# Graph attention layer with per-node softmax, residual add and row normalisation

A Trainium2 kernel in raw Bass, and a series of changes to it. Each change is traced through the code, then its result is given.

The kernel first projects all node rows on the TensorEngine, stores sent and received rows to DRAM, and builds a plan that selects `blocks_path` or `tiles_path`. In `blocks_path` each engine runs its own `iterations` loop: some turns are peeled in Python, a `Fori` covers three blocks per trip, and a fixed tail follows. Sync loads indices, rows and `x` and stores `y_buf`; Pool gathers sent rows and does the last normalisation steps; ScalarE, TensorE and Vector compute scores, softmax weights and sums for staggered blocks. The attention result plus `x` goes into the single buffer `yx`, its statistics into `mv`, and the normalised rows into one of three `y_buf` slots. Ordering between engines is by explicit semaphores, with `y_free` starting at 3 credits and gaining one per finished store.

## The inputs

The reference program's inputs, by name, type and shape:

~~~text
x: float32 [12500, 256]
src: int32 [200000]
dst: int32 [200000]
L0_gnn_Wi: float32 [256, 8, 32]
L0_gnn_bi: float32 [8, 32]
L0_gnn_Wj: float32 [256, 8, 32]
L0_gnn_bj: float32 [8, 32]
L0_gnn_a_w: float32 [32]
L0_gnn_a_b: float32 []
~~~

## The kernel

This version passes the check below. Parts that the changes do not touch are left out, as marked.

~~~python
from contextlib import ExitStack
import concourse.bass as bass
from concourse import mybir
F32 = mybir.dt.float32
F32R = mybir.dt.float32r
I32 = mybir.dt.int32
ALU = mybir.AluOpType
ACT = mybir.ActivationFunctionType
P = 128
D = 256
HEADS = 8
HD = D // HEADS
TILES = 18
GROUP = 3
GROUPS = TILES // GROUP
COLS = GROUP * P
BLOCK_EDGES = TILES * P
FRAME = TILES + 2
ROW = D + HEADS
XBUFS = 4
BATCH = 3
BIG = 1.0e30
STEP = 2.0 ** 90
NO_NODE = 1 << 14
E_MAX = 1.0e9
EPS = 1e-5
class Block_:
    def __init__(self, u, c, blocks, least=0):
        self.u, self.c, self.blocks, self.least = u, c, blocks, least
        self.fixed = isinstance(u, int)
    def shift(self, d):
        return Block_(self.u, self.c + d, self.blocks, self.least)
    @property
    def exists(self):
        if not self.fixed:
            assert self.c >= -3 * self.least
            return True
        return 0 <= 3 * self.u + self.c < self.blocks
    @property
    def is_last(self):
        return self.fixed and 3 * self.u + self.c == self.blocks - 1
    @property
    def buf(self):
        return self.c % 3
    @property
    def index(self):
        return self.u * 3 + self.c
    def count(self, per_block, more=0):
        return self.u * (3 * per_block) + (self.c * per_block + more)
    def uses(self, per_use):
        return self.u * per_use + (self.c // 3 + 1) * per_use
    def positive(self, per_block, more=0):
        return (3 * self.least + self.c) * per_block + more > 0
def behind(i, g, lag):
    s = g - lag
    return i.shift(s // GROUPS), s % GROUPS
def gnn_program(nc, x, src, dst, wi, bi, wj, bj, aw, ab, out):
# ... lines 58 to 63 left out
    s_dram = nc.dram_tensor("sent_rows", [blocks * P, D], F32).ap()
    r_dram = nc.dram_tensor("received_rows", [blocks * P, 2 * D], F32).ap()
    srcp = nc.dram_tensor("src_padded", [n_edges + BLOCK_EDGES], I32).ap()
    dstp = nc.dram_tensor("dst_padded", [edge_tiles * P + BLOCK_EDGES], I32).ap()
    state = nc.dram_tensor("node_states", [(blocks + 1) * P, ROW + HEADS], F32).ap()
    ptr_dram = nc.dram_tensor("row_starts", [bounds], I32).ap()
    ctx = ExitStack()
    with ctx:
        def sb(name, shape, dt=F32):
            return ctx.enter_context(nc.sbuf_tensor(name, shape, dt))
        def sem(name):
            return ctx.enter_context(nc.semaphore(name))
# ... lines 76 to 169 left out
        z_ps = ctx.enter_context(nc.psum_tensor("z_ps", [P, 2, 2, 512], F32))
        pm = ctx.enter_context(nc.psum_tensor("pm", [P, 4, 512], F32))
# ... lines 172 to 181 left out
        def frame_flat(t, k):
            return t[:, k].rearrange("p h f -> p (h f)")
# ... lines 184 to 285 left out
        block = ctx.enter_context(nc.Block())
        def iterations(eng, body, first=-1, last=None, peeled=1):
            last = blocks + 3 if last is None else last
            turns = max((blocks - 2) // 3, peeled)
            for c in range(first, min(3 * peeled, last + 1)):
                body(Block_(0, c, blocks))
            if turns > peeled:
                with eng.Fori(peeled, turns) as u:
                    for c in range(3):
                        body(Block_(u, c, blocks, peeled))
            for c in range(3 * turns, last + 1):
                body(Block_(0, c, blocks))
        def projected_tiles(eng, body):
            turns = (blocks - 1) // XBUFS
            for a in range(XBUFS):
                body(0, a)
            if turns > 1:
                with eng.Fori(1, turns) as v:
                    for a in range(XBUFS):
                        body(v, a)
            for a in range(blocks - XBUFS * turns):
                body(turns, a)
        def past(v, a, n):
            return (XBUFS * v + a if isinstance(v, int) else XBUFS + a) >= n
        def stored(a):
            return 16 * -(-(blocks - a) // XBUFS)
        @block.sync
        def _(sp):
            sp.dma_start(firsts_i[0:1, :], dst.rearrange("(a e) -> a e", a=1)[:, 0:n_edges:P],
                         allow_slow_non_contiguous=True).then_inc(s_first, 16)
            for k in range(2):
                sp.dma_start(w_sb[:, k, 0:D], wi[k * P:(k + 1) * P, :]).then_inc(s_const, 16)
                sp.dma_start(w_sb[:, k, D:2 * D], wj[k * P:(k + 1) * P, :]).then_inc(s_const, 16)
            sp.dma_start(bias[:, 0:D], bi.broadcast_to([P, D])).then_inc(s_const, 16)
            sp.dma_start(bias[:, D:2 * D], bj.broadcast_to([P, D])).then_inc(s_const, 16)
            for g in range(P // HD):
                sp.dma_start(aw_sb[g * HD:(g + 1) * HD, :], aw).then_inc(s_const, 16)
            sp.dma_start(ab_sb[:, :], ab.broadcast_to([P, 1])).then_inc(s_const, 16)
            sp.dma_start(aw_row[:, :], aw.rearrange("c a -> a c").broadcast_to([P, HD])).then_inc(s_const, 16)
            sp.dma_start(srcp[0:n_edges], src).then_inc(s_pad, 16)
            sp.dma_start(dstp[0:n_edges], dst).then_inc(s_pad, 16)
# ... lines 327 to 332 left out
            def load_rows(v, a):
                rows = last_rows if isinstance(v, int) and XBUFS * v + a == blocks - 1 else P
                if past(v, a, XBUFS):
                    sp.wait_ge(s_xtr, v * XBUFS + (a - XBUFS + 1))
                    sp.sem_inc(sp_passed, 1)
                sp.dma_start(xt[0:rows, a, :], x[bass.ds(v * (XBUFS * P) + a * P, rows), :]).then_inc(s_xt[a], 16)
            def store_r(v, a):
                sp.wait_ge(s_rlo, v * XBUFS + (a + 1))
                sp.sem_inc(sp_passed, 1)
                sp.dma_start(r_dram[bass.ds(v * (XBUFS * P) + a * P, P), :],
                             rhl[:, a].bitcast(F32).rearrange("p a b -> p (a b)")).then_inc(s_r_out[a], 16)
            def project(v, a):
                load_rows(v, a)
                if past(v, a, XBUFS):
                    store_r(v - 1, a)
# ... lines 348 to 361 left out
            def blocks_path():
                sp.sem_inc(y_free, 3)
                def load(j):
                    old = j.shift(-3)
                    start = sp.value_load(starts[0:1, bass.ds(j.index, 1)], min_val=0, max_val=n_edges)
                    first_row = j.count(P)
                    if old.exists:
                        for g in range(GROUPS):
                            sp.wait_ge(gathered[old.buf][g], old.uses(16 * GROUP))
                        sp.sem_inc(sp_passed, 1)
                        sp.wait_ge(prepped, old.count(1, 1))
                        sp.sem_inc(sp_passed, 1)
                        sp.wait_ge(z_done, old.count(GROUPS, GROUPS))
                        sp.sem_inc(sp_passed, 1)
                    k = j.buf
                    sp.dma_start(src_i[:, k, :], srcp[bass.ds(start, BLOCK_EDGES)].rearrange(
                        "(p j) -> p j", j=TILES)).then_inc(src_in[k], 16)
                    sp.dma_start(dst_i[:, k, :], dstp[bass.ds(start, BLOCK_EDGES)].rearrange(
                        "(p j) -> p j", j=TILES)).then_inc(dst_in[k], 16)
                    sp.dma_start(r_buf[:, k].bitcast(F32).rearrange("p a b -> p (a b)"),
                                 r_dram[bass.ds(first_row, P), :]).then_inc(r_in[k], 16)
                def load_x(i):
                    old, k = i.shift(-3), i.buf
                    rows = last_rows if i.is_last else P
                    first_row = i.count(P)
                    if old.exists:
                        sp.wait_ge(yx_done, old.count(1, 1))
                        sp.sem_inc(sp_passed, 1)
                    sp.dma_start(x_buf[0:rows, k, :], x[bass.ds(first_row, rows), :]).then_inc(x_in[k], 16)
                def store_y(b):
                    rows = last_rows if b.is_last else P
                    first_row = b.count(P)
                    sp.wait_ge(y_done, b.count(1, 1))
                    sp.sem_inc(sp_passed, 1)
                    sp.dma_start(out[bass.ds(first_row, rows), :], y_buf[0:rows, b.buf, :]).then_inc(y_out, 16)
                    sp.wait_ge(y_out, b.count(16, 16))
                    sp.sem_inc(y_free, 1)
                load(Block_(0, 0, blocks))
                for a in range(XBUFS):
                    sp.wait_ge(s_r_out[a], stored(a))
                def body(i):
                    if i.shift(2).exists:
                        load(i.shift(2))
                    if i.exists:
                        load_x(i)
                    if i.shift(-3).exists:
                        store_y(i.shift(-3))
                iterations(sp, body)
            def tiles_path():
                for a in range(XBUFS):
                    sp.wait_ge(s_r_out[a], stored(a))
                sp.wait_ge(g_first_made, 1)
                with sp.Fori(0, blocks + 1) as b:
                    sp.dma_start(state[bass.ds(b * P, P), :], g_old[:, :]).then_inc(g_first_out, 16)
                with sp.Fori(0, edge_tiles) as t:
                    sp.wait_ge(g_tile_over, t + 1)
                    sp.sem_inc(sp_passed, 1)
                    sp.dma_start(g_src[:, :], srcp[bass.ds(t * P, P)].rearrange("(p a) -> p a", a=1)).then_inc(g_edges, 16)
                    sp.dma_start(g_dst[:, :], dstp[bass.ds(t * P, P)].rearrange("(p a) -> p a", a=1)).then_inc(g_edges, 16)
                sp.wait_ge(g_tile_over, edge_tiles + 1)
                def finish(b, rows):
                    sp.dma_start(g_old[:, :], state[bass.ds(b * P, P), :]).then_inc(g_rows_in, 16)
                    sp.dma_start(x_buf[0:rows, 0, :], x[bass.ds(b * P, rows), :]).then_inc(g_rows_in, 16)
                    sp.wait_ge(y_done, b + 1)
                    sp.sem_inc(sp_passed, 1)
                    sp.dma_start(out[bass.ds(b * P, rows), :], y_buf[0:rows, 0, :]).then_inc(y_out, 16)
                    sp.wait_ge(y_out, b * 16 + 16)
                    sp.sem_inc(sp_passed, 1)
                with sp.Fori(0, blocks - 1) as b:
                    finish(b, P)
                finish(blocks - 1, last_rows)
# ... lines 433 to 439 left out
        def _(pool):
# ... lines 441 to 459 left out
            ).then_inc(s_edge_row, 16)
            def store_s(v, a):
                pool.wait_ge(s_sr, v * XBUFS + (a + 1))
                pool.sem_inc(pool_passed, 1)
                pool.dma_start(s_dram[bass.ds(v * (XBUFS * P) + a * P, P), :],
                               sr[:, a, 0:D]).then_inc(s_s_out[a], 16)
            projected_tiles(pool, store_s)
            for a in range(XBUFS):
                pool.wait_ge(s_s_out[a], stored(a))
            def scale_rows(k, before):
                def step(n):
                    pool.wait_ge(newton, before * 5 + n)
                    pool.sem_inc(pool_passed, 1)
                pool.wait_ge(rs0_done, before + 1)
                pool.sem_inc(pool_passed, 1)
                pool.tensor_scalar(nt[:, 0:1], mv[:, 1:2], EPS, None, ALU.add).then_inc(newton, 1)
                step(1)
                pool.tensor_tensor(nt[:, 1:2], nt[:, 0:1], rs0[:, :], ALU.mult).then_inc(newton, 1)
                step(2)
                pool.tensor_tensor(nt[:, 2:3], nt[:, 1:2], rs0[:, :], ALU.mult).then_inc(newton, 1)
                step(3)
                pool.tensor_scalar(nt[:, 3:4], nt[:, 2:3], -0.5, 1.5, ALU.mult, ALU.add).then_inc(newton, 1)
                step(4)
                pool.tensor_tensor(rs1[:, :], nt[:, 3:4], rs0[:, :], ALU.mult).then_inc(newton, 1)
                step(5)
                pool.tensor_scalar(y_buf[:, k, :], yx[:, :], mv[:, 0:1], rs1[:, 0:1], ALU.subtract,
                                   ALU.mult).then_inc(y_done, 1)
            def blocks_path():
                def gather(j, g):
                    k, old = j.buf, j.shift(-3)
                    if old.exists:
                        pool.wait_ge(out_done, old.count(GROUPS, g + 1))
                        pool.sem_inc(pool_passed, 1)
                    for t in range(GROUP * g, GROUP * (g + 1)):
                        pool.indirect_dma_start(
                            out=s_buf[:, k, t, 0:D], out_offset=None, in_=s_dram,
                            in_offset=bass.IndirectOffsetOnAxis(ap=src_i[:, k, t:t + 1], axis=0),
                        ).then_inc(gathered[k][g], 16)
                def penalties(b):
                    pool.wait_ge(ends_done, b.count(1, 1))
                    pool.sem_inc(pool_passed, 1)
                    if b.positive(1):
                        pool.wait_ge(carry_done, b.count(1))
                        pool.sem_inc(pool_passed, 1)
                    for n in range(2):
                        pool.tensor_tensor(penf[:, n, 1:P], dts[:, 1, 0:P - 1], dts[:, 1 - n, 1:P], ALU.subtract)
                    for n in range(2):
                        last = pool.tensor_tensor(penb[:, n, 0:P - 1], dts[:, n, 0:P - 1], dts[:, 0, 1:P], ALU.subtract)
                    last.then_inc(pens_done, 1)
                def body(j):
                    if j.exists:
                        pool.wait_ge(src_in[j.buf], j.uses(16))
                        pool.sem_inc(pool_passed, 1)
                    for g in range(GROUPS):
                        if j.exists:
                            gather(j, g)
                        if g == 1 and j.shift(-2).exists:
                            penalties(j.shift(-2))
                        b = j.shift(-4)
                        if g == 3 and b.exists:
                            pool.wait_ge(y_free, b.count(1, 1))
                            pool.sem_inc(pool_passed, 1)
                            scale_rows(b.buf, b.count(1))
                iterations(pool, body, first=0, last=blocks + 3, peeled=2)
            def tiles_path():
                pool.wait_ge(g_first_out, 16 * (blocks + 1))
                pool.sem_inc(g_tile_over, 1)
                with pool.Fori(0, edge_tiles) as t:
                    pool.wait_ge(g_index, t + 1)
                    pool.sem_inc(pool_passed, 1)
                    for rows, table, index in ((g_sp[:, 0:D], s_dram, g_src), (g_r[:, :], r_dram, g_node),
                                               (g_old[:, :], state, g_row)):
                        pool.indirect_dma_start(
                            out=rows, out_offset=None, in_=table,
                            in_offset=bass.IndirectOffsetOnAxis(ap=index[:, 0:1], axis=0),
                        ).then_inc(g_gathered, 16)
                    pool.wait_ge(g_new_done, t + 1)
                    pool.sem_inc(pool_passed, 1)
                    pool.indirect_dma_start(
                        out=state, out_offset=bass.IndirectOffsetOnAxis(ap=g_row[:, 0:1], axis=0),
                        in_=g_new[:, :], in_offset=None,
                    ).then_inc(g_scattered, 16)
                    pool.wait_ge(g_scattered, t * 16 + 16)
                    pool.sem_inc(g_tile_over, 1)
                with pool.Fori(0, blocks) as b:
                    scale_rows(0, b)
            pool.wait_ge(s_plan, 1)
            plan_now = pool.value_load(plan[0:1, 0:1], min_val=0, max_val=1)
            with pool.If(plan_now == 0):
                blocks_path()
            with pool.Else():
                tiles_path()
        @block.scalar
        def _(act):
            act.preload_act_table_set("natural_log_exp_and_others")
# ... lines 555 to 562 left out
            def split_hi(v, a):
                act.wait_ge(s_sr, v * XBUFS + (a + 1))
                if past(v, a, XBUFS):
                    act.wait_ge(s_r_out[a % XBUFS], (v + a // XBUFS) * 16)
                act.activation(rhl[:, a % XBUFS, 0, :], sr[:, a % XBUFS, D:2 * D], ACT.Copy).then_inc(s_rhi, 1)
            projected_tiles(act, project)
            split_hi(0, blocks - 1)
            def blocks_path():
                def slot(i, g):
                    par = g % 2
                    if i.exists:
                        act.wait_ge(z_done, i.count(GROUPS, g + 1))
                        act.activation(e_buf[:, par], z_ps[:, par, :, 0:COLS], ACT.Exp).then_inc(exp_done, 1)
                    j, h = behind(i, g, 1)
                    if j.exists:
                        act.wait_ge(ln_done, j.count(GROUPS, h + 1))
                        for hf in range(2):
                            act.activation(e_buf[:, 1 - par, hf], e_buf[:, 1 - par, hf], ACT.Exp,
                                           scale=-1.0).then_inc(r_done, 1)
                    if i.exists:
                        act.wait_ge(cut_done, i.count(GROUPS, g + 1))
                        act.activation(e_buf[:, par], e_buf[:, par], ACT.Square, bias=1.0).then_inc(sq_done, 1)
                    b = i.shift(-1)
                    if g == GROUPS - 1 and b.exists:
                        act.wait_ge(diff_done, b.count(1, 1))
                        act.activation(s_buf[:, b.buf, :, D:ROW].rearrange("p j h -> p h j"), diff[:, :, :],
                                       ACT.Exp).then_inc(p_done, 1)
                    j, h = behind(i, g, -2)
                    if j.exists:
                        act.wait_ge(selT_tr, j.count(GROUPS, h + 1))
                        act.activation(selT[:, par, :], selT_ps, ACT.Copy).then_inc(selT_done, 1)
                    j, h = behind(i, g, 3)
                    if j.exists and h % BATCH == BATCH - 1:
                        w = h // BATCH
                        act.wait_ge(ltt_done, j.count(2, w + 1))
                        first = 1 + w * BATCH * GROUP
                        act.activation(
                            logit[:, j.buf, :, first:first + BATCH * GROUP].rearrange("p h (v t) -> p t v h", t=GROUP),
                            ltt_ps.rearrange("p (t q) -> p t q", t=GROUP)[:, :, 0:BATCH * HEADS].rearrange(
                                "p t (v h) -> p t v h", h=HEADS),
                            ACT.Identity, bias=ab_sb[:, 0:1]).then_inc(logit_done, 1)
                    b = i.shift(-1)
                    if b.exists and g == 1:
                        act.wait_ge(ends_tr, b.count(1, 1))
                        if b.positive(1):
                            act.wait_ge(pens_done, b.count(1))
                        act.activation(dts[:, :, :].rearrange("h a p -> h (a p)"), edge_first_ps,
                                       ACT.Copy).then_inc(ends_done, 1)
                    j, h = behind(i, g, 2)
                    if j.exists and h % BATCH == BATCH - 1:
                        w = h // BATCH
                        act.wait_ge(score_done, j.count(GROUPS, h + 1))
                        if j.positive(2, w):
                            act.wait_ge(ltt_done, j.count(2, w))
                        act.activation(lts[:, :], lt_ps, ACT.Copy).then_inc(lt_done, 1)
                    b = i.shift(-3)
                    if g == 3 and b.exists:
                        act.wait_ge(mv_done, b.count(1, 1))
                        act.activation(lnv[:, :], mv[:, 1:2], ACT.Ln, bias=eps_sb[:, 0:1]).then_inc(lnv_done, 1)
                    if i.exists:
                        act.wait_ge(sq_done, i.count(GROUPS, g + 1))
                        act.activation(e_buf[:, par], e_buf[:, par], ACT.Ln, bias=1.0).then_inc(ln_done, 1)
                    if g == 3 and b.exists:
                        act.wait_ge(lnv_done, b.count(1, 1))
                        act.activation(rs0[:, :], lnv[:, :], ACT.Exp, scale=-0.5).then_inc(rs0_done, 1)
                def body(i):
                    for g in range(GROUPS):
                        slot(i, g)
                iterations(act, body)
            def tiles_path():
                with act.Fori(0, edge_tiles) as t:
                    act.wait_ge(g_z_done, t + 1)
                    act.activation(g_e, g_z, ACT.Exp).then_inc(g_e_done, 1)
                    act.wait_ge(g_cut_done, t + 1)
                    act.activation(g_e, g_e, ACT.Square, bias=1.0).then_inc(g_q_step, 1)
                    act.wait_ge(g_q_step, t * 2 + 1)
                    act.activation(g_e, g_e, ACT.Ln, bias=1.0).then_inc(g_q_step, 1)
                    act.wait_ge(g_q_step, t * 2 + 2)
                    act.activation(g_e, g_e, ACT.Exp, scale=-1.0).then_inc(g_r_done, 1)
                    act.wait_ge(g_args_done, t + 1)
                    act.activation(g_sp[:, D:ROW], g_args[:, 0, :], ACT.Exp)
                    act.activation(g_fade[:, :], g_args[:, 1, :], ACT.Exp).then_inc(g_p_done, 1)
                def finish(b):
                    act.wait_ge(mv_done, b + 1)
                    act.activation(lnv[:, :], mv[:, 1:2], ACT.Ln, bias=eps_sb[:, 0:1]).then_inc(lnv_done, 1)
                    act.wait_ge(lnv_done, b + 1)
                    act.activation(rs0[:, :], lnv[:, :], ACT.Exp, scale=-0.5).then_inc(rs0_done, 1)
                with act.Fori(0, blocks) as b:
                    finish(b)
# ... lines 652 to 658 left out
        def _(pe):
# ... lines 660 to 666 left out
            def product(v, a):
                pe.wait_ge(s_xT, v * XBUFS + (a + 1))
                if past(v, a, 2):
                    pe.wait_ge(s_sr, v * XBUFS + (a - 1))
                for k in range(2):
                    last = pe.matmul(z_ps[:, a % 2, 1, :], xT[:, a % 2, k, :], w_sb[:, k, :], start=k == 0, stop=k == 1)
                last.then_inc(s_proj, 1)
# ... lines 674 to 689 left out
            def blocks_path():
                def slot(i, g):
# ... lines 692 to 759 left out
                    if j.exists:
# ... lines 761 to 766 left out
                        last.then_inc(out_done, 1)
                def body(i):
                    for g in range(GROUPS):
                        slot(i, g)
                iterations(pe, body)
            def tiles_path():
                with pe.Fori(0, edge_tiles) as t:
                    pe.wait_ge(g_index, t + 1)
                    pe.matmul(g_dst_ps, g_dstf[:, 0:1].broadcast_to([P, P]), ident[:, :],
                              start=True, stop=True).then_inc(g_dst_all, 1)
                    pe.wait_ge(g_logit_done, t + 1)
                    for h in range(HEADS):
                        last = pe.matmul(g_logit_ps[:, h // 4, (h % 4) * P:(h % 4 + 1) * P],
                                         g_logit[:, h:h + 1].broadcast_to([P, P]), ident[:, :], start=True, stop=True)
                    last.then_inc(g_logit_all, 1)
                    pe.wait_ge(g_msg_done, t + 1)
                    pe.matmul(g_sum_ps, g_like[:, :], g_sp[:, :], start=True, stop=True).then_inc(g_sum_done, 1)
# ... lines 784 to 790 left out
        def _(dve):
# ... lines 792 to 794 left out
            dve.memset(carry[:, :, :], -BIG).then_inc(s_dve_const, 1)
            dve.memset(penf[:, :, :], 0.0).then_inc(s_dve_const, 1)
            dve.memset(penb[:, :, :], 0.0).then_inc(s_dve_const, 1)
            for k in range(3):
                dve.memset(nbase[:, k:k + 1], -float(P * k)).then_inc(s_dve_const, 1)
# ... lines 800 to 811 left out
            dve.wait_ge(s_firsts_f, 3)
            dve.reduce_sum(n_tiles_before[:, :], before[:, :], mybir.AxisListType.X).then_inc(s_firsts_f, 1)
            dve.wait_ge(s_firsts_f, 4)
            dve.tensor_scalar(at_tile[:, :], n_tiles_before[:, :], -1.0, 0.0, ALU.add, ALU.max).then_inc(s_firsts_f, 1)
# ... lines 816 to 827 left out
            dve.scalar_tensor_tensor(starts_i[0:bounds, :], at_tile[0:bounds, :], float(P), n_before[0:bounds, :],
                                     ALU.mult, ALU.add).then_inc(s_starts_i, 1)
            dve.wait_ge(s_const, 16 * (8 + P // HD))
            for hf in range(2):
                for q in range(P // HD):
                    for v in range(BATCH):
                        at = v * HEADS + hf * (P // HD) + q
                        last = dve.tensor_scalar(score_w[q * HD:(q + 1) * HD, v, hf, at:at + 1],
                                                 aw_sb[q * HD:(q + 1) * HD, :], -2.0, None, ALU.mult)
            last.then_inc(s_setup, 1)
            def project(v, a):
# ... lines 839 to 841 left out
                dve.tensor_tensor(sr[:, a, :], z_ps[:, a % 2, 1, :], bias[:, :], ALU.add).then_inc(s_sr, 1)
                if past(v, a, 1):
                    split_lo(v, a - 1)
            def split_lo(v, a):
                dve.wait_ge(s_rhi, v * XBUFS + (a + 1))
                dve.tensor_tensor(rhl[:, a % XBUFS, 1, :], sr[:, a % XBUFS, D:2 * D],
                                  rhl[:, a % XBUFS, 0, :].bitcast(F32), ALU.subtract).then_inc(s_rlo, 1)
            projected_tiles(dve, project)
            split_lo(0, blocks - 1)
            def blocks_path():
                def prep(j, part):
                    k = j.buf
                    if part == 0:
                        dve.wait_ge(dst_in[k], j.uses(16))
                        dve.tensor_scalar(dl[:, k, :], dst_i[:, k, :], nbase[:, k:k + 1], None,
                                          ALU.add).then_inc(prep_step, 1)
                        dve.memset(logit[:, k, :, 0:FRAME:FRAME - 1], -BIG)
                    elif part == 1:
                        dve.wait_ge(prep_step, j.count(3, 1))
                        dve.tensor_scalar(dlb[:, k, :], dl[:, k, :], STEP, None, ALU.mult).then_inc(prep_step, 1)
                        dve.tensor_scalar(nbase[:, k:k + 1], nbase[:, k:k + 1], -3.0 * P, None,
                                          ALU.add).then_inc(prep_step, 1)
                    else:
                        dve.wait_ge(prep_step, j.count(3, 3))
                        dve.tensor_tensor(
                            pen[:, k, 0:HEADS * FRAME].rearrange("p (h f) -> p h f", f=FRAME)[:, :, 2:TILES + 1],
                            dlb[:, k, None, 0:TILES - 1].broadcast_to([P, HEADS, TILES - 1]),
                            dlb[:, k, None, 1:TILES].broadcast_to([P, HEADS, TILES - 1]),
                            ALU.subtract).then_inc(prepped, 1)
                def scans(k):
                    dve.tensor_tensor_scan(fwd[:, :, :].rearrange("p h f -> p (h f)"), pen[:, k, 0:HEADS * FRAME],
                                           frame_flat(logit, k), -BIG, ALU.add, ALU.max)
                    return dve.tensor_tensor_scan(bwd[:, :, :].rearrange("p h f -> p (h f)")[:, ::-1],
                                                  pen[:, k, 1:HEADS * FRAME + 1][:, ::-1],
                                                  frame_flat(logit, k)[:, ::-1], -BIG, ALU.add, ALU.max)
                def slot(i, g):
# ... lines 878 to 883 left out
                    if j.exists:
                        if j.positive(GROUPS, h - 1):
                            dve.wait_ge(score_done, j.count(GROUPS, h - 1))
                        for hf in range(2):
                            dve.wait_ge(r_done, j.count(2 * GROUPS, 2 * h + hf + 1))
                            dve.scalar_tensor_tensor(h_buf[:, 1 - par, hf], e_buf[:, 1 - par, hf], 0.5,
                                                     z_ps[:, 1 - par, hf, 0:COLS], ALU.subtract,
                                                     ALU.mult).then_inc(h_done, 1)
                    if g == 1 and third.exists:
                        dve.wait_ge(yx_done, third.count(1, 1))
                        dve.bn_stats(stats[:, :], yx[:, :]).then_inc(stats_done, 1)
                    if g == 0 and coming.exists:
                        prep(coming, 0)
                    if g == 4 and before.exists:
                        dve.wait_ge(carry_tr, before.count(1, 1))
                        dve.tensor_copy(logit[:, before.buf, :, 0:FRAME:FRAME - 1].rearrange("p h a -> p a h"),
                                        carry_ps.rearrange("p (a h) -> p a h", a=2)).then_inc(carry_in, 1)
                    j, h = behind(i, g, -5)
                    if j.exists:
                        old = j.shift(-3)
                        dve.wait_ge(prep_step, j.count(3, 1))
                        if old.exists:
                            dve.wait_ge(out_done, old.count(GROUPS, h + 1))
                        dve.tensor_tensor(
                            sel[:, j.buf, GROUP * h:GROUP * (h + 1), :],
                            node_col[:, None, :].broadcast_to([P, GROUP, P]),
                            dl[:, j.buf, GROUP * h:GROUP * (h + 1), None].broadcast_to([P, GROUP, P]),
                            ALU.is_equal).then_inc(sel_done, 1)
                    if g == 1 and coming.exists:
                        prep(coming, 1)
                    if before.exists and g == 2:
                        dve.wait_ge(logit_done, before.count(2, 2))
                        scans(before.buf).then_inc(scan_done, 1)
                    if before.exists and g == 3:
                        dve.wait_ge(scan_tr, before.count(1, 1))
                        dve.wait_ge(pens_done, before.count(1, 1))
                        dve.tensor_tensor_scan(tf[:, :], penf[:, 0, :], edge_first_ps[:, 0:P], -BIG, ALU.add, ALU.max)
                        dve.tensor_tensor_scan(tb[:, ::-1], penb[:, 0, ::-1], edge_first_ps[:, P:2 * P][:, ::-1], -BIG,
                                               ALU.add, ALU.max).then_inc(tscan_done, 1)
                    if before.exists and g == 4:
                        dve.wait_ge(carry_in, before.count(1, 1))
                        scans(before.buf).then_inc(rescan_done, 1)
                    b = i.shift(-2)
                    if g == GROUPS - 1 and b.exists:
# ... lines 928 to 930 left out
                    if j.exists:
                        dve.wait_ge(p_done, j.count(1, 1))
                        rows = s_buf[:, j.buf, GROUP * h:GROUP * (h + 1), :]
                        sent = rows[:, :, 0:D].rearrange("p j (h c) -> p j h c", h=HEADS)
                        dve.tensor_tensor(sent, sent, rows[:, :, D:ROW][:, :, :, None].broadcast_to([P, GROUP, HEADS, HD]),
                                          ALU.mult).then_inc(msg_done, 1)
                    if before.exists and g == 3:
                        dve.wait_ge(tscan_done, before.count(1, 1))
                        dve.tensor_tensor(carry[:, 0, 1:P], tf[:, 0:P - 1], penf[:, 1, 1:P], ALU.add)
                        dve.tensor_tensor(carry[:, 1, 0:P - 1], tb[:, 1:P], penb[:, 1, 0:P - 1],
                                          ALU.add).then_inc(carry_done, 1)
                    if before.exists and g == 4:
                        dve.wait_ge(rescan_done, before.count(1, 1))
                        dve.tensor_tensor(top[:, :, :], fwd[:, :, 1:TILES + 1], bwd[:, :, 1:TILES + 1],
                                          ALU.max).then_inc(top_done, 1)
                    if g == 1 and coming.exists:
                        prep(coming, 2)
                    if g == 0 and third.exists:
                        dve.wait_ge(acc_read, third.count(1, 1))
                        dve.wait_ge(x_in[third.buf], third.uses(16))
                        dve.wait_ge(y_free, third.count(1, 3))
                        dve.tensor_tensor(yx[:, :], y[:, :], x_buf[:, third.buf, :], ALU.add).then_inc(yx_done, 1)
                    if g == GROUPS - 1 and b.exists:
                        dve.wait_ge(den_done, b.count(1, 1))
                        dve.reciprocal(rden[:, :], den[:, :]).then_inc(rden_done, 1)
                        dve.wait_ge(rden_done, b.count(1, 1))
                        dve.tensor_tensor(y[:, :].rearrange("p (h c) -> p h c", h=HEADS),
                                          acc_ps[:, 0:D].rearrange("p (h c) -> p h c", h=HEADS),
                                          rden[:, :, None].broadcast_to([P, HEADS, HD]), ALU.mult).then_inc(acc_read, 1)
                    if before.exists and g == 4:
                        dve.wait_ge(top_done, before.count(1, 1))
                        dve.tensor_tensor(diff[:, :, :], logit[:, before.buf, :, 1:TILES + 1], top[:, :, :],
                                          ALU.subtract).then_inc(diff_done, 1)
                    if g == 1 and third.exists:
                        dve.wait_ge(stats_done, third.count(1, 1))
                        dve.sem_inc(dve_passed, 1)
                        dve.bn_aggr(mv[:, :], stats[:, :]).then_inc(mv_done, 1)
                def body(i):
                    for g in range(GROUPS):
                        slot(i, g)
                iterations(dve, body)
            def tiles_path():
                dve.memset(g_old[:, 0:ROW], 0.0)
                dve.memset(g_old[:, ROW:ROW + HEADS], -BIG).then_inc(g_first_made, 1)
                with dve.Fori(0, edge_tiles) as t:
                    def step(n):
                        dve.wait_ge(g_step, t * 11 + n)
                    dve.wait_ge(g_edges, t * 32 + 32)
                    dve.tensor_scalar(g_node[:, :], g_dst[:, :], float(n_nodes - 1), None, ALU.min)
                    dve.tensor_scalar(g_row[:, :], g_dst[:, :], float(blocks * P), None, ALU.min)
                    dve.tensor_scalar(g_dstf[:, :], g_dst[:, :], float(blocks * P), None, ALU.min).then_inc(g_index, 1)
                    dve.wait_ge(g_gathered, t * 48 + 48)
                    dve.tensor_tensor(g_h, g_r[:, 0:D], g_r[:, D:2 * D], ALU.add).then_inc(g_step, 1)
                    step(1)
                    dve.tensor_tensor(g_z, g_h, g_sp[:, 0:D], ALU.add).then_inc(g_z_done, 1)
                    dve.wait_ge(g_dst_all, t + 1)
                    dve.tensor_scalar(g_like[:, :], g_dst_ps, g_dstf[:, 0:1], None, ALU.is_equal).then_inc(g_step, 1)
                    step(2)
                    dve.tensor_scalar(g_pen[:, :], g_like[:, :], -1.0, BIG, ALU.add, ALU.mult).then_inc(g_step, 1)
                    dve.wait_ge(g_e_done, t + 1)
                    dve.tensor_scalar(g_e, g_e, E_MAX, None, ALU.min).then_inc(g_cut_done, 1)
                    dve.wait_ge(g_r_done, t + 1)
                    dve.scalar_tensor_tensor(g_h, g_e, 0.5, g_z, ALU.subtract, ALU.mult).then_inc(g_step, 1)
                    step(4)
                    by_head = g_h.rearrange("p (h c) -> p h c", h=HEADS)
                    dve.tensor_tensor(by_head, by_head, aw_row[:, None, :].broadcast_to([P, HEADS, HD]),
                                      ALU.mult).then_inc(g_step, 1)
                    step(5)
                    dve.reduce_sum(g_logit0[:, :], by_head, mybir.AxisListType.X).then_inc(g_step, 1)
# ... lines 1000 to 1015 left out
                    step(9)
                    dve.tensor_tensor(g_drop[:, :], old_max, new_max, ALU.subtract).then_inc(g_step, 1)
                    dve.tensor_tensor(g_args[:, 0, :], g_logit[:, :], new_max, ALU.subtract)
                    step(10)
# ... lines 1020 to 1022 left out
                    dve.tensor_tensor(sent, sent, g_sp[:, D:ROW, None].broadcast_to([P, HEADS, HD]),
                                      ALU.mult).then_inc(g_msg_done, 1)
                    dve.tensor_tensor(g_old[:, 0:D].rearrange("p (h c) -> p h c", h=HEADS),
                                      g_old[:, 0:D].rearrange("p (h c) -> p h c", h=HEADS),
                                      g_fade[:, :, None].broadcast_to([P, HEADS, HD]), ALU.mult)
                    dve.tensor_tensor(g_old[:, D:ROW], g_old[:, D:ROW], g_fade[:, :], ALU.mult).then_inc(g_step, 1)
                    step(11)
                    dve.wait_ge(g_sum_done, t + 1)
                    dve.tensor_tensor(g_new[:, 0:ROW], g_old[:, 0:ROW], g_sum_ps, ALU.add).then_inc(g_new_done, 1)
                def finish(b):
                    dve.wait_ge(g_rows_in, b * 32 + 32)
                    dve.tensor_scalar(den[:, :], g_old[:, D:ROW], 1e-30, None, ALU.max).then_inc(den_done, 1)
                    dve.wait_ge(den_done, b + 1)
                    dve.reciprocal(rden[:, :], den[:, :]).then_inc(rden_done, 1)
                    dve.wait_ge(rden_done, b + 1)
                    dve.tensor_tensor(y[:, :].rearrange("p (h c) -> p h c", h=HEADS),
                                      g_old[:, 0:D].rearrange("p (h c) -> p h c", h=HEADS),
                                      rden[:, :, None].broadcast_to([P, HEADS, HD]), ALU.mult).then_inc(acc_read, 1)
                    dve.wait_ge(acc_read, b + 1)
                    dve.tensor_tensor(yx[:, :], y[:, :], x_buf[:, 0, :], ALU.add).then_inc(yx_done, 1)
                    dve.wait_ge(yx_done, b + 1)
                    dve.bn_stats(stats[:, :], yx[:, :]).then_inc(stats_done, 1)
                    dve.wait_ge(stats_done, b + 1)
                    dve.sem_inc(dve_passed, 1)
                    dve.bn_aggr(mv[:, :], stats[:, :]).then_inc(mv_done, 1)
                with dve.Fori(0, blocks) as b:
                    finish(b)
            dve.wait_ge(s_drops_row, 1)
            dve.reduce_max(unfit[0:1, 0:1], pm[0:1, 3, 0:P], mybir.AxisListType.X)
            dve.wait_ge(s_starts, 16)
            dve.tensor_tensor(runs[:, :], starts[0:1, 1:bounds], starts[0:1, 0:blocks], ALU.subtract).then_inc(s_plan_step, 1)
            dve.wait_ge(s_plan_step, 1)
            dve.reduce_max(unfit[0:1, 1:2], runs[:, :], mybir.AxisListType.X).then_inc(s_plan_step, 1)
            dve.wait_ge(s_plan_step, 2)
            dve.tensor_scalar(unfit[0:1, 2:3], unfit[0:1, 1:2], float(BLOCK_EDGES), None, ALU.is_gt).then_inc(s_plan_step, 1)
# ... lines 1058 to 1067 left out
_INS = ['x', 'src', 'dst', 'L0_gnn_Wi', 'L0_gnn_bi', 'L0_gnn_Wj', 'L0_gnn_bj', 'L0_gnn_a_w', 'L0_gnn_a_b']
_SHAPES = {'L0_gnn_Wi': (D, D), 'L0_gnn_bi': (1, D), 'L0_gnn_Wj': (D, D), 'L0_gnn_bj': (1, D),
           'L0_gnn_a_w': (HD, 1), 'L0_gnn_a_b': (1, 1)}
def kernel(**inputs):
# ... lines 1072 to 1077 left out
    for name in _INS:
# ... lines 1079 to 1081 left out
        args.append(nc.dram_tensor(f"in_{name}_dram", a.shape, _mybir.dt.from_np(a.dtype), kind="ExternalInput").ap())
    shape = arrays["in_x_dram"].shape
    args.append(nc.dram_tensor("out_0_dram", shape, F32, kind="ExternalOutput").ap())
# ... lines 1085 to 1088 left out
~~~

## The check

Each version is built for the chip and then run in the instruction-level simulator with its race detector on. The run must end, and the outputs must be finite and agree with the reference within bounds. A version can fail by a data race (a PSUM bank conflict among them), a semaphore race, a deadlock, NaN or inf, wrong values, a read of memory that it has not written, or a refusal by the build. The simulator fills memory that was never written with NaN and refuses most reads of bytes that still belong to an earlier tile.

## Change 1, to the kernel above

~~~diff
--- before.py
+++ after.py
@@ -466,7 +466,7 @@
             projected_tiles(pool, store_s)
             for a in range(XBUFS):
                 pool.wait_ge(s_s_out[a], stored(a))
-            def scale_rows(k, before):
+            def refine(before):
                 def step(n):
                     pool.wait_ge(newton, before * 5 + n)
                     pool.sem_inc(pool_passed, 1)
@@ -481,9 +481,6 @@
                 pool.tensor_scalar(nt[:, 3:4], nt[:, 2:3], -0.5, 1.5, ALU.mult, ALU.add).then_inc(newton, 1)
                 step(4)
                 pool.tensor_tensor(rs1[:, :], nt[:, 3:4], rs0[:, :], ALU.mult).then_inc(newton, 1)
-                step(5)
-                pool.tensor_scalar(y_buf[:, k, :], yx[:, :], mv[:, 0:1], rs1[:, 0:1], ALU.subtract,
-                                   ALU.mult).then_inc(y_done, 1)
             def blocks_path():
                 def gather(j, g):
                     k, old = j.buf, j.shift(-3)
@@ -501,11 +498,11 @@
                     if b.positive(1):
                         pool.wait_ge(carry_done, b.count(1))
                         pool.sem_inc(pool_passed, 1)
-                    for n in range(2):
-                        pool.tensor_tensor(penf[:, n, 1:P], dts[:, 1, 0:P - 1], dts[:, 1 - n, 1:P], ALU.subtract)
-                    for n in range(2):
-                        last = pool.tensor_tensor(penb[:, n, 0:P - 1], dts[:, n, 0:P - 1], dts[:, 0, 1:P], ALU.subtract)
-                    last.then_inc(pens_done, 1)
+                    pool.tensor_tensor(penf[:, :, 1:P], dts[:, 1:2, 0:P - 1].broadcast_to([HEADS, 2, P - 1]),
+                                       dts[:, ::-1, 1:P], ALU.subtract)
+                    pool.tensor_tensor(penb[:, :, 0:P - 1], dts[:, :, 0:P - 1],
+                                       dts[:, 0:1, 1:P].broadcast_to([HEADS, 2, P - 1]),
+                                       ALU.subtract).then_inc(pens_done, 1)
                 def body(j):
                     if j.exists:
                         pool.wait_ge(src_in[j.buf], j.uses(16))
@@ -517,9 +514,7 @@
                             penalties(j.shift(-2))
                         b = j.shift(-4)
                         if g == 3 and b.exists:
-                            pool.wait_ge(y_free, b.count(1, 1))
-                            pool.sem_inc(pool_passed, 1)
-                            scale_rows(b.buf, b.count(1))
+                            refine(b.count(1))
                 iterations(pool, body, first=0, last=blocks + 3, peeled=2)
             def tiles_path():
                 pool.wait_ge(g_first_out, 16 * (blocks + 1))
@@ -542,7 +537,7 @@
                     pool.wait_ge(g_scattered, t * 16 + 16)
                     pool.sem_inc(g_tile_over, 1)
                 with pool.Fori(0, blocks) as b:
-                    scale_rows(0, b)
+                    refine(b)
             pool.wait_ge(s_plan, 1)
             plan_now = pool.value_load(plan[0:1, 0:1], min_val=0, max_val=1)
             with pool.If(plan_now == 0):
@@ -616,13 +611,13 @@
                             act.wait_ge(ltt_done, j.count(2, w))
                         act.activation(lts[:, :], lt_ps, ACT.Copy).then_inc(lt_done, 1)
                     b = i.shift(-3)
-                    if g == 3 and b.exists:
+                    if g == 2 and b.exists:
                         act.wait_ge(mv_done, b.count(1, 1))
                         act.activation(lnv[:, :], mv[:, 1:2], ACT.Ln, bias=eps_sb[:, 0:1]).then_inc(lnv_done, 1)
                     if i.exists:
                         act.wait_ge(sq_done, i.count(GROUPS, g + 1))
                         act.activation(e_buf[:, par], e_buf[:, par], ACT.Ln, bias=1.0).then_inc(ln_done, 1)
-                    if g == 3 and b.exists:
+                    if g == 2 and b.exists:
                         act.wait_ge(lnv_done, b.count(1, 1))
                         act.activation(rs0[:, :], lnv[:, :], ACT.Exp, scale=-0.5).then_inc(rs0_done, 1)
                 def body(i):
@@ -848,6 +843,10 @@
                                   rhl[:, a % XBUFS, 0, :].bitcast(F32), ALU.subtract).then_inc(s_rlo, 1)
             projected_tiles(dve, project)
             split_lo(0, blocks - 1)
+            def scale_rows(k, before):
+                dve.wait_ge(newton, before * 5 + 5)
+                dve.tensor_scalar(y_buf[:, k, :], yx[:, :], mv[:, 0:1], rs1[:, 0:1], ALU.subtract,
+                                  ALU.mult).then_inc(y_done, 1)
             def blocks_path():
                 def prep(j, part):
                     k = j.buf
@@ -894,6 +893,9 @@
                         dve.bn_stats(stats[:, :], yx[:, :]).then_inc(stats_done, 1)
                     if g == 0 and coming.exists:
                         prep(coming, 0)
+                    if g == 0 and i.shift(-4).exists:
+                        dve.wait_ge(y_free, i.shift(-4).count(1, 1))
+                        scale_rows(i.shift(-4).buf, i.shift(-4).count(1))
                     if g == 4 and before.exists:
                         dve.wait_ge(carry_tr, before.count(1, 1))
                         dve.tensor_copy(logit[:, before.buf, :, 0:FRAME:FRAME - 1].rearrange("p h a -> p a h"),
@@ -948,7 +950,8 @@
                     if g == 0 and third.exists:
                         dve.wait_ge(acc_read, third.count(1, 1))
                         dve.wait_ge(x_in[third.buf], third.uses(16))
-                        dve.wait_ge(y_free, third.count(1, 3))
+                        if third.positive(1):
+                            dve.wait_ge(y_done, third.count(1))
                         dve.tensor_tensor(yx[:, :], y[:, :], x_buf[:, third.buf, :], ALU.add).then_inc(yx_done, 1)
                     if g == GROUPS - 1 and b.exists:
                         dve.wait_ge(den_done, b.count(1, 1))
@@ -968,7 +971,7 @@
                 def body(i):
                     for g in range(GROUPS):
                         slot(i, g)
-                iterations(dve, body)
+                iterations(dve, body, last=blocks + 4, peeled=2)
             def tiles_path():
                 dve.memset(g_old[:, 0:ROW], 0.0)
                 dve.memset(g_old[:, ROW:ROW + HEADS], -BIG).then_inc(g_first_made, 1)
@@ -1045,6 +1048,7 @@
                     dve.wait_ge(stats_done, b + 1)
                     dve.sem_inc(dve_passed, 1)
                     dve.bn_aggr(mv[:, :], stats[:, :]).then_inc(mv_done, 1)
+                    scale_rows(0, b)
                 with dve.Fori(0, blocks) as b:
                     finish(b)
             dve.wait_ge(s_drops_row, 1)
~~~

The final scaling into `y_buf` moves from Pool to the Vector engine, one iteration after the block's statistics, `penalties` uses two wider subtractions, and `lnv` and `rs0` move to slot 2. Two things are to be checked: whether every load the Vector engine needs before `scale_rows` is issued ahead of `store_y`'s wait on `y_done`, and whether `yx`, `mv` and `rs1` keep a block's values until `scale_rows` reads them.

Sync enters `store_y(b)` in iteration b+3, after `load` of block b+5 and `load_x` of b+3. Vector calls `scale_rows` for b in slot 0 of iteration b+4. Ahead of it stands `prep(coming, 0)`; slot 1 uses `sel` of block i+1, so that prep wants `dst_in` of b+5, already issued. That load waits on block b+2, and `load_x` on `yx_done` for b, none needing Vector work past iteration b+3. `newton` reaches 5b+5 through `rs0_done` from ScalarE's iteration b+3, and `y_free` >= b+1 needs stores only through b-3. No wait leads back to `store_y(b)`.

The next write of `yx` is the add for b+1, behind `y_done` >= b+1, which `scale_rows` of b posts. With `peeled=2` the smallest loop value in `third.positive(1)` is 6-3 = 3, so every trip has the wait. `bn_aggr` overwrites `mv` after that wait. Pool's next `rs1` write follows `rs0_done`, `lnv_done` and `mv_done` from that `bn_aggr`. In `penalties`, `dts[:, ::-1, 1:P]` supplies index 1-n, and `pens_done` still rises once per block.

Verdict: it passes the check.

Result: the version passed the check.

## Change 2, to the kernel above

~~~diff
--- before.py
+++ after.py
@@ -948,7 +948,6 @@
                     if g == 0 and third.exists:
                         dve.wait_ge(acc_read, third.count(1, 1))
                         dve.wait_ge(x_in[third.buf], third.uses(16))
-                        dve.wait_ge(y_free, third.count(1, 3))
                         dve.tensor_tensor(yx[:, :], y[:, :], x_buf[:, third.buf, :], ALU.add).then_inc(yx_done, 1)
                     if g == GROUPS - 1 and b.exists:
                         dve.wait_ge(den_done, b.count(1, 1))
~~~

The Vector engine's wait on `y_free` before the add that writes `yx` is removed, leaving the waits on `acc_read` and `x_in`. Two things are to be checked: whether Pool's read of `yx` in `scale_rows` for the preceding block is ordered before this add by a remaining semaphore, and whether Pool's reads of `mv` there are ordered before the next `bn_aggr` overwrites it.

`yx` is one buffer. Vector's add for block 1 runs in slot 0 of iteration 4, and Pool's `scale_rows` for block 0 reads `yx` in slot 3 of Pool's iteration 4. The add keeps `acc_read` >= 2, which Vector posts itself in slot 5 of iteration 3, and `x_in[1]` >= 16. That load is `load_x` of block 1, issued in Sync's iteration 1, before any `store_y` has waited on `y_done`.

The newest Pool work Vector has waited for is `pens_done` >= 3, in slot 3 of iteration 3. Pool posts it from `penalties` of block 2, in slot 1 of its iteration 4. The gathers of slots 2 and 3 and the whole of `scale_rows` come after that increment. Nothing orders Pool's read of `yx` before the add, so the pair is a data race, and real data can be overwritten under the reader.

`mv` has a second fault. `bn_aggr` for block 1 waits on `stats_done` >= 2, which follows `yx_done` of that same add; Pool posts neither, while `scale_rows` still reads `mv[:, 0:1]`. It sits in slot 1, so the write of `yx` in slot 0 is met first.

Verdict: it fails with a data race.

Result: the version failed with a data race.

~~~text
RaceCondition: Single-core race (core 0)
WRITE(yx) without proper synchronization with prior op READ(yx) which is Pool instruction #215, but this WRITE is only synchronized with Pool instructions through #203.
Prior Instruction I-1053 :  PL TensorScalarPtr out=[dt.float32@y_buf_set:[[768, 128], [1, 256]]] in=[dt.float32@yx_set:[[256, 128], [1, 256]], dt.float32@mv_set:[[2, 128], [1, 1]], dt.float32@rs1_set:[[1, 128], [1, 1]]] op0=AluOpType.subtract reverse0=False op1=AluOpType.mult reverse1=False apply_transpose=False is_tensor_scalar_addr=False is_scalar_tensor_tensor=False is_tensor_tensor_scan=False negate_second_output=False  update:S[y_done]++1
[cut]
~~~

## Change 3, on top of change 1

~~~diff
--- before.py
+++ after.py
@@ -404,9 +404,9 @@
                         load(i.shift(2))
                     if i.exists:
                         load_x(i)
-                    if i.shift(-3).exists:
-                        store_y(i.shift(-3))
-                iterations(sp, body)
+                    if i.shift(-4).exists:
+                        store_y(i.shift(-4))
+                iterations(sp, body, last=blocks + 4, peeled=2)
             def tiles_path():
                 for a in range(XBUFS):
                     sp.wait_ge(s_r_out[a], stored(a))
@@ -617,7 +617,7 @@
                     if i.exists:
                         act.wait_ge(sq_done, i.count(GROUPS, g + 1))
                         act.activation(e_buf[:, par], e_buf[:, par], ACT.Ln, bias=1.0).then_inc(ln_done, 1)
-                    if g == 2 and b.exists:
+                    if g == 3 and b.exists:
                         act.wait_ge(lnv_done, b.count(1, 1))
                         act.activation(rs0[:, :], lnv[:, :], ACT.Exp, scale=-0.5).then_inc(rs0_done, 1)
                 def body(i):
~~~

The sync engine calls `store_y` one iteration later, with two peeled turns and a longer tail, and the activation that writes `rs0` moves from slot 2 to slot 3. Two things are to be checked: whether `rs0_done` still arrives without depending on the `scale_rows` that waits for `newton`, and whether `store_y` covers every block once while its `y_done` waits and Vector's `y_free` waits can all be met.

ScalarE issues `lnv` in slot 2 of iteration b+3 and `rs0` at the end of slot 3. `lnv_done` is ScalarE's own, and `mv_done` comes from Vector's slot 1. The slot 3 waits on the way, `z_done`, `ln_done`, `cut_done`, `selT_tr` and `sq_done`, all concern block b+3. Vector calls `scale_rows` for b only in slot 0 of iteration b+4. The `pens_done` Vector awaits in slot 3 of b+3 is posted in slot 1 of Pool's iteration b+4, ahead of `refine` in slot 3. So `rs0_done` needs nothing behind the wait on `newton`.

Calls run from i = -1 to blocks+4, so i-4 meets each of 0 to blocks-1 once. In the loop the smallest offset is -4, within the asserted -6, and the final block falls to fixed calls, so `is_last` works. Before `store_y(b)` in iteration b+4, `load` waits on block b+3 and `load_x` on `yx_done` >= b+2. That add follows `scale_rows` of b and needs `load_x` of b+1, long issued. `y_free` >= b+1 takes 3 credits and stores through b-3, finished in Sync's iteration b+1. Every `y_done` wait is met.

Verdict: it passes the check.

Result: the version passed the check.

## Change 4, on top of change 3

~~~diff
--- before.py
+++ after.py
@@ -617,7 +617,7 @@
                     if i.exists:
                         act.wait_ge(sq_done, i.count(GROUPS, g + 1))
                         act.activation(e_buf[:, par], e_buf[:, par], ACT.Ln, bias=1.0).then_inc(ln_done, 1)
-                    if g == 3 and b.exists:
+                    if g == 2 and b.exists:
                         act.wait_ge(lnv_done, b.count(1, 1))
                         act.activation(rs0[:, :], lnv[:, :], ACT.Exp, scale=-0.5).then_inc(rs0_done, 1)
                 def body(i):
@@ -950,8 +950,6 @@
                     if g == 0 and third.exists:
                         dve.wait_ge(acc_read, third.count(1, 1))
                         dve.wait_ge(x_in[third.buf], third.uses(16))
-                        if third.positive(1):
-                            dve.wait_ge(y_done, third.count(1))
                         dve.tensor_tensor(yx[:, :], y[:, :], x_buf[:, third.buf, :], ALU.add).then_inc(yx_done, 1)
                     if g == GROUPS - 1 and b.exists:
                         dve.wait_ge(den_done, b.count(1, 1))
~~~

The activation that writes `rs0` returns to slot 2, and the Vector engine's wait on `y_done` before the add into `yx` is removed. Two things are to be checked: whether Vector program order alone keeps that add from overwriting `yx` before the preceding block's `scale_rows` has read it, and whether Pool's next write of `rs1` in `refine` stays ordered after that `scale_rows`.

Vector issues `scale_rows` for block 0 in slot 0 of iteration 4; it reads `yx` and posts `y_done`. Later in that slot the add for block 1 writes `yx`, behind `acc_read` >= 2 and `x_in[1]` >= 16. The first was posted in slot 5 of iteration 3, before `scale_rows`; the second belongs to a load from Sync's iteration 1. The waits between, `prep_step`, `out_done` and `p_done`, cover work of iteration 3.

So no semaphore shows `scale_rows` complete when the add starts. The Trainium skill's page "VectorE: DVE Perf Modes" calls the gap between two ops a start-to-start gap, not a data-visibility fence. The race detector therefore sees the write of `yx` unsynchronised with that read: a data race. The page measured stale data for a read after a write, not for this write after a read, so the rule broken here is the check's.

Pool's next write of `rs1` waits through `rs0_done`, `lnv_done`, `mv_done`, `stats_done` and `yx_done` of block 1. That chain begins at the add itself, queued behind `scale_rows`, so the conflict on `yx` is met before it.

Verdict: it fails with a data race.

Result: the version failed with a data race.

~~~text
RaceCondition: Single-core race (core 0)
WRITE(yx) without proper synchronization with prior op READ(yx) which is DVE instruction #434, but this WRITE is only synchronized with DVE instructions through #428.
Prior Instruction I-5266 : DVE TensorScalarPtr wait:S[newton]>=5 out=[dt.float32@y_buf_set:[[768, 128], [1, 256]]] in=[dt.float32@yx_set:[[256, 128], [1, 256]], dt.float32@mv_set:[[2, 128], [1, 1]], dt.float32@rs1_set:[[1, 128], [1, 1]]] op0=AluOpType.subtract reverse0=False op1=AluOpType.mult reverse1=False apply_transpose=False is_tensor_scalar_addr=False is_scalar_tensor_tensor=False is_tensor_tensor_scan=False negate_second_output=False  update:S[y_done]++1
[cut]
~~~
